# A change to a kernel

A Trainium2 kernel in raw Bass. Each change is traced through the code before it is run; then its result is given, and at the end why.

## The inputs

The reference program's inputs, by name, type and shape:

~~~text
x: float32 [6250, 32]
src: int32 [106250]
dst: int32 [106250]
edge_attr_3: float32 [106250, 3]
L0_gnn_g: float32 [32, 192]
L0_gnn_mu: float32 [6, 3]
L0_gnn_sigma: float32 [6, 3]
L0_gnn_root: float32 [32, 32]
L0_gnn_bias: float32 [32]
L1_gnn_W1_l: float32 [32, 64]
L1_gnn_b1: float32 [64]
L1_gnn_W1_r: float32 [32, 64]
L1_gnn_W2_l: float32 [64, 32]
L1_gnn_b2: float32 [32]
L1_gnn_W2_r: float32 [64, 32]
L2_gnn_stn1_w: float32 [125, 1, 64]
L2_gnn_stn1_b: float32 [64]
L2_gnn_stn2_w: float32 [125, 64, 64]
L2_gnn_stn2_b: float32 [64]
L2_gnn_stn3_w: float32 [64, 64]
L2_gnn_stn3_b: float32 [64]
L2_gnn_stn4_w: float32 [64, 3]
L2_gnn_stn4_b: float32 [3]
L2_gnn_conv_w: float32 [125, 32, 32]
L2_gnn_conv_b: float32 [32]
L3_gnn_W_l_in: float32 [64, 32]
L3_gnn_b_l_in: float32 [64]
L3_gnn_W_r_in: float32 [64, 32]
L3_gnn_W_l_out: float32 [32, 64]
L3_gnn_b_l_out: float32 [32]
L3_gnn_W_r_out: float32 [32, 64]
~~~

## The kernel

This version passes the check below. Parts that the changes do not touch are left out, as marked.

~~~python
from contextlib import ExitStack
import numpy as np
import concourse.bass as bass
from concourse import mybir
F32 = mybir.dt.float32
I32 = mybir.dt.int32
I16 = mybir.dt.int16
BF16 = mybir.dt.bfloat16
F16 = mybir.dt.float16
ALU = mybir.AluOpType
ACT = mybir.ActivationFunctionType
AX = mybir.AxisListType
ENG = mybir.EngineType
ds = bass.ds
P = 128
N = 6250
E = 106250
C = 32
NB = -(-N // P)
NP = NB * P
EP, EJ = P, 832
# ... lines 22 to 28 left out
G = 4
R = 4
STEP = G * R
TILES_N = -(-((E + NB * (P - 1)) // P) // STEP) * STEP
# ... lines 33 to 35 left out
RUN = 8
PAYW = RUN // 2 + 1
QUADS = P // RUN
TILES_D = -(-((E + (RUN - 1) * NB * NB + NB * (P - RUN)) // P + 1) // STEP) * STEP
UBD = 6
NTD = -(-((E + (RUN - 1) * NB * NB + NB * (P - RUN)) // P + 1) // (UBD * G))
assert NTD * UBD * G <= TILES_D
DSETS = TILES_D * QUADS // P
SSETS = -(-(((E + (RUN - 1) * NB * NB) // RUN + NB * (P - 1)) // P + 1) // 16) * 16
RUNW = 112
assert NT * TURN == TILES_N and NT % 2 == 0
CELLS = 64
TILES_C = -(-((E + CELLS * (P - 1)) // P) // STEP) * STEP
TD = TILES_D + STEP
TC = TILES_C + G
AW = C + 1
PER_BANK = 512 // AW
ABANKS = -(-NB // PER_BANK)
PER_BANK2 = 512 // (2 * AW)
ABANKS2 = -(-NB // PER_BANK2)
MQ = 8
MAPLEN = MQ * P
assert max(TILES_C, TILES_N, TILES_D, SSETS) <= MAPLEN
KS, KD = 5, 3
KW = KS ** KD
KG = 6
XW = KG * C
FAR = float(1 << 20)
RLOC, RSRC, RDLOC, RATT, RFRAC, RROWR, RROWC, RBLK, RW = 0, 1, 2, 3, 6, 9, 10, 11, 12
MSRC, MLOC, MATT, MGAU, MFRAC, MROWR, MROWC, META = 0, 1, 2, 5, 11, 14, 15, 16
DREC = XW + META
SRC, LOC, ATT, NEWP, FRAC, ROWR, ROWC, DW = 0, 1, 2, 5, 8, 11, 12, 13
# ... lines 68 to 71 left out
def build(nc, A, out, debug=None):
    ctx = ExitStack()
    with ctx:
        uniq = [0]
        def sb_in(c, name, shape, dt=F32):
            uniq[0] += 1
            return c.enter_context(nc.sbuf_tensor(f"{name}_{uniq[0]}", shape, dt))
        phase_sems = []
        def sem_in(c, name):
            uniq[0] += 1
            phase_sems.append(nc.alloc_semaphore(f"{name}_{uniq[0]}"))
            return phase_sems[-1]
# ... lines 84 to 87 left out
        def dram(name, shape, dt=F32):
            return nc.dram_tensor(name, shape, dt).ap()
# ... lines 90 to 96 stand in the diff
        src_d = dram("src_d", (P * TILES_D,))
        run_ids = dram("run_ids", (P * SSETS, PAYW))
        loc_s = dram("loc_s", (SSETS * RUN * P,), BF16)
        F1, F2 = 64, 32
        cell1 = dram("cell1", (P * TC, F1 + 4))
# ... lines 102 to 104 left out
        iota_f = sb_in(ctx, "iota_f", [P, P])
        ident = sb_in(ctx, "ident", [P, P])
        ident_b = sb_in(ctx, "ident_b", [P, P], BF16)
        before = sb_in(ctx, "before", [P, P])
        ones = sb_in(ctx, "ones", [P, P])
        lane_c = sb_in(ctx, "lane_c", [P, 1])
# ... lines 111 to 114 left out
        maps = {k: sb_in(ctx, f"maps_{k}", [1, tiles], I32) for k, tiles in (
# ... lines 116 to 119 left out
        tick = nc.alloc_semaphore("tick")
        def bcast(ap, shape):
            return ap.to_broadcast(shape)
        def sort_bases(then, c, totals):
            tot_i, nt, st, endt = c["tot_i"], c["nt"], c["st"], c["endt"]
            bins = totals.shape[-1]
            then(nc.vector.tensor_scalar(tot_i[:, :], totals, float(P - 1), None, ALU.add))
            then(nc.vector.tensor_scalar(tot_i[:, :], tot_i[:, :], 7, None, ALU.arith_shift_right))
            then(nc.vector.tensor_copy(nt[:, :], tot_i[:, :]))
# ... lines 129 to 134 stand in the diff
            then(nc.vector.tensor_tensor(cmp[:, :, B], bcast(endt[:, B].unsqueeze(1), [P, MQ, bins]),
                                         bcast(tau[:, :].unsqueeze(2), [P, MQ, bins]), ALU.is_le))
            then(nc.vector.tensor_reduce(tb[:, :], cmp[:, :, B], AX.X, ALU.add))
            then(nc.vector.tensor_scalar(tb[:, :], tb[:, :], float(bins - 1), None, ALU.min))
            if tag[0] == "c":
                then(nc.vector.tensor_copy(tbi[:, :], tb[:, :]))
                then(nc.vector.tensor_scalar(c["d0"][:, :], tbi[:, :], 4, None, ALU.arith_shift_right))
                then(nc.vector.tensor_scalar(c["d1"][:, :], tbi[:, :], 2, None, ALU.arith_shift_right))
# ... lines 143 to 160 stand in the diff
        def count_bins(v, c, key, bins):
            marks = c["marks"]
            for b in range(bins):
                if b >= 2:
                    v.wait_ge(c["counted"], b - 1)
                nc.vector.tensor_scalar(marks[b % 2][:, :], key, iota_f[:, b:b + 1], None, ALU.is_equal).then_inc(c["marked"], 1)
            nc.vector.memset(c["rank"][:, :], NOWHERE).then_inc(c["kept"], 1)
# ... lines 168 to 178 left out
        def keep_ranks(v, then, c, key, bins, tiles, row_out):
            marks, rank, pos, lane, half = c["marks"], c["rank"], c["pos"], c["lane"], c["rank"].shape[1] // 2
            def keep(b):
                v.wait_ge(c["ranked"], b + 1)
                v.wait_ge(c["kept"], b + 1)
# ... lines 184 to 226 left out
        def rank_pe(pe, c, bins):
            marks, half = c["marks"], c["rank"].shape[1] // 2
            pe.wait_ge(c["carried"], 1)
            for b in range(bins):
                pe.wait_ge(c["marked"], bins + b + 1)
                if b >= 2:
                    pe.wait_ge(c["kept"], b)
                for h in range(2):
                    at = ps[:, 4 + 2 * (b % 2) + h, 0:half]
# ... lines 236 to 239 left out
        def sort_pe(pe, c, bins):
            count_pe(pe, c, bins)
            pe.wait_ge(c["spread"], 1)
# ... lines 243 to 256 stand in the diff
            s["marks"] = [sb_in(c, f"mark{n}", [P, cols], BF16) for n in range(2)]
            s["parts"] = sb_in(c, "parts", [P, cols], F16)
# ... lines 259 to 270 left out
        def sort_consts(then, s):
# ... lines 272 to 276 left out
            then(nc.vector.tensor_tensor(s["twice"][:, :], ident[:, 0:CELLS], ident[:, CELLS:P], ALU.add))
            then(nc.vector.scalar_tensor_tensor(out=place[:, :], in0=ident[:, 0:CELLS], scalar=float(P), in1=ident[:, CELLS:P],
# ... lines 279 to 285 stand in the diff
        def cells_dve(then, pseudo, i0, frac, key):
            then(nc.vector.tensor_scalar(frac, pseudo, float(KS - 1), None, ALU.mult))
            then(nc.vector.tensor_scalar(i0, frac, 1.0, None, ALU.is_ge))
            then(nc.vector.scalar_tensor_tensor(out=i0, in0=frac, scalar=2.0, in1=i0, op0=ALU.is_ge, op1=ALU.add))
            then(nc.vector.scalar_tensor_tensor(out=i0, in0=frac, scalar=3.0, in1=i0, op0=ALU.is_ge, op1=ALU.add))
# ... lines 291 to 296 left out
        def chain(v, sem):
            at = [0]
            def then(ins):
                at[0] += 1
                ins.then_inc(sem, 1)
                v.wait_ge(sem, at[0])
# ... lines 303 to 332 left out
        def blank_tables(eng, sem, tables):
            parts, filled = 8, 0
            for table, pad, tiles in tables:
                groups = tiles // 2
                view = table.rearrange("(p t u) w -> p t (u w)", p=P, u=2)
# ... lines 338 to 351 left out
        with ExitStack() as c:
            src_i = sb_in(c, "src_i", [EP, EJ], I32)
            dst_i = sb_in(c, "dst_i", [EP, EJ], I32)
            att = sb_in(c, "att", [EP, EJ, 3])
            key = sb_in(c, "key", [EP, EJ])
# ... lines 357 to 409 left out
                def _(pool):
                    nc.gpsimd.iota(iota_i[:, :], [[1, P]], 0, 0).then_inc(s_io, 1)
                    nc.gpsimd.iota(lane_i[:, :], [[0, 1]], 0, 1).then_inc(s_io, 1)
                    nc.gpsimd.iota(tau_i[:, :], [[1, MQ]], 0, MQ).then_inc(s_io, 1)
                @block.tensor
                def _(pe):
                    sort_pe(pe, srt["r"], 50)
                    sort_pe(pe, srt["c1"], CELLS)
# ... lines 418 to 484 left out
                def _(act):
                    scatter_feed(act, rings, rec_n[:, :, RROWR], rec_n[:, :, :], 0, True)
                    act.wait_ge(s_var, 1)
                    nc.scalar.activation(std[:, :], var[:, :], ACT.Sqrt).then_inc(s_std, 1)
                    with act.Fori(1, NTURN) as i:
                        scatter_feed(act, rings, rec_n[:, :, RROWR], rec_n[:, :, :], i, False)
                @block.gpsimd
                def _(pool):
                    scatter_pool(pool, rings, rec_r, P * TILES_N)
# ... lines 494 to 560 left out
        NI, NID = TILES_N // STEP, TILES_D // STEP
# ... lines 562 to 568 left out
        def one_hot(oh, rec, t, word):
            return hot_of(oh, rec[:, ds(t, G), word])
        def block_ids(eng, key, t, top, count=G):
            _, ids = nc.values_load_multi_w_load_instructions(
                maps[key][0:1, ds(t, count)], engines=[eng], min_val=0, max_val=top,
                skip_runtime_bounds_check_because="the map's entries are bounded where it is made")
            return ids
        def place_by_runs(row_d):
            COLS = TILES_N
# ... lines 578 to 596 left out
                    def _(sp):
                        sp.dma_start(rec_s[:, :, :].rearrange("p t w -> p (t w)"), rec_r.rearrange("(p t) w -> p (t w)", p=P)).then_inc(s_ld, 16)
                        sp.dma_start(tb_i[:, :], map_dram["r"].rearrange("(p q) -> p q", q=MQ)).then_inc(s_ld, 16)
                        sp.dma_start(map_i[:, :], bcast(map_dram["r"].unsqueeze(0), [CELLS, MAPLEN])).then_inc(s_ld, 16)
                        sort_sp(sp, w, "d", "d")
                        sort_sp(sp, w2, "s", "s")
                        sp.wait_ge(s_ld, 48)
# ... lines 604 to 684 left out
        def split_planes(then, to, rows, rest, t=None):
# ... lines 686 to 700 left out
        def layer_norm(hT, kept=None, planes=None):
# ... lines 702 to 758 left out
                    def _(sp):
                        sp.wait_ge(s_h, 1)
# ... lines 761 to 777 left out
        def send_runs(planes):
            W = RUNW
            RING = 4
            UNROLL = 16
            HU = UNROLL // 2
# ... lines 783 to 787 left out
            with ExitStack() as c:
                loc, hot = sb_in(c, "loc", [P, 2, HU, RUN * P], BF16), sb_in(c, "hot", [P, RING, RUN * P], BF16)
# ... lines 790 to 792 left out
                s_hot, s_pick, s_fill, s_idx = (sem_in(c, n) for n in ("hot", "picked", "filled", "indexed"))
                with nc.Block() as block:
# ... lines 795 to 829 left out
                    def _(act):
                        def body(i, first):
                            for m in range(UNROLL):
                                k, u = i * UNROLL + m, m // HU
                                if m % HU == 0:
                                    if not first:
                                        act.wait_ge(sent[u], 16 * HU * i)
                                    nc.scalar.copy(idx[:, u, :], to_run[:, ds(i * UNROLL + m, HU)]).then_inc(s_idx, 1)
                                act.wait_ge(s_pick, k + 1 + RING)
                                nc.scalar.copy(rec[:, m, :].bitcast(BF16).rearrange("p (h w) -> p h w", h=2),
                                               ps[:, 2 * (m % RING):2 * (m % RING) + 2, 0:HR * W]).then_inc(s_fill, 1)
                        turns(act, TURNS, body)
                    @block.gpsimd
                    def _(pool):
                        last_row = nc.gpsimd.to_reg(DSETS * P - 1)
                        with pool.Fori(0, TURNS) as i:
                            for m in range(UNROLL):
                                u = m // HU
                                if m % HU == 0:
                                    pool.wait_ge(s_idx, 2 * i + u + 1)
                                    nc.gpsimd.sem_inc(tick, 1)
                                if m % 2 == 0:
                                    pool.wait_ge(s_fill, i * UNROLL + m + 2 + RING)
                                    nc.gpsimd.sem_inc(tick, 1)
# ... lines 854 to 856 left out
                                    bounds_check=last_row, oob_is_err=False).then_inc(sent[u], 16)
                        for u in range(2):
# ... lines 859 to 993 stand in the diff
                for b in range(DSETS):
# ... lines 995 to 999 left out
        def source_runs(pay, idx):
# ... lines 1001 to 1004 left out
            with ExitStack() as c:
# ... lines 1006 to 1008 left out
                loc, none = sb_in(c, "loc", [P, DSETS, RUN]), sb_in(c, "none", [P, DSETS, RUN])
                number, number_f = sb_in(c, "number", [P, DSETS], I32), sb_in(c, "number_f", [P, DSETS])
                map_i, of_tile = (h1[0:CELLS, MAPLEN * n:MAPLEN * n + TILES_D] for n in (1, 2))
                map_i = map_i.bitcast(I32)
                sel, shift = sb_in(c, "sel", [P, CH, CELLS]), sb_in(c, "shift", [P, DSETS])
                quads = sb_in(c, "quads", [CELLS, 2, CH * RUN, QUADS])
                locs, loc_tile = sb_in(c, "locs", [P, TILES_D]), sb_in(c, "loc_tile", [P, 8, P], BF16)
# ... lines 1016 to 1027 stand in the diff
                        sp.dma_start(runs[:, :, :], src_d.rearrange("(b p i) -> p b i", p=P, i=RUN)).then_inc(s_io, 16)
                        sp.wait_ge(s_empty, 2)
                        sp.dma_start(run_ids.rearrange("(p b) w -> p (b w)", p=P), empty[:, :, :].rearrange("p b w -> p (b w)")).then_inc(s_far, 16)
                        sp.wait_ge(s_loc_kept, 1)
                        sp.dma_start(loc_d.rearrange("(q p l) -> p q l", q=8, l=P), loc_tile[0:QT, :, :]).then_inc(s_locs_out, 16)
                        sp.wait_ge(s_io, 32)
# ... lines 1034 to 1039 stand in the diff
                    @block.tensor
                    def _(pe):
# ... lines 1042 to 1045 left out
                        pe.wait_ge(s_locs, 1)
                        for q in range(8):
                            tr = nc.tensor.transpose(ps[0:QT, 6 + q // 4, (q % 4) * P:(q % 4 + 1) * P], locs[:, q * QT:(q + 1) * QT], ident[:, :])
                        tr.then_inc(s_loc_turned, 1)
                        pe.wait_ge(s_kept, 1)
# ... lines 1051 to 1060 left out
                    def _(act):
                        act.wait_ge(s_tile, 1)
                        for ch, (b0, nb) in enumerate(chunks):
                            if ch >= 2:
                                act.wait_ge(s_shift, ch - 1)
                            nc.scalar.copy(quads[:, ch % 2, 0:nb * RUN, :],
                                           bcast(of_tile[:, b0 * RUN:(b0 + nb) * RUN].unsqueeze(2), [CELLS, nb * RUN, QUADS])).then_inc(s_quads, 1)
# ... lines 1068 to 1118 left out
                    def _(sp):
                        sp.dma_start(back[:, :, :], run_ids.rearrange("(b p) w -> p b w", p=P)).then_inc(s_io, 16)
                        sp.wait_ge(s_kept, 1)
                        sp.dma_start(loc_s.rearrange("(q r p) -> r q p", r=P, p=P), by_set[:, :, :]).then_inc(s_io, 16)
                        sp.wait_ge(s_io, 32)
# ... lines 1124 to 1134 left out
                    def _(pe):
                        pe.wait_ge(s_loc, 1)
                        for q in range(FULL_Q):
                            tr = nc.tensor.transpose(turned[:, q * P:(q + 1) * P], loc[:, q * P:(q + 1) * P], ident_b[:, :])
                        tr.then_inc(s_turned, 1)
# ... lines 1140 to 1143 left out
        def product(bank, rows, terms, sem=None):
# ... lines 1145 to 1153 left out
        def turn(bank, y, rows, sem):
            for j in range(7):
                tr = nc.tensor.transpose(ps[:, bank, j * rows:(j + 1) * rows], y[0:rows, j * P:(j + 1) * P], ident[0:rows, 0:rows])
            tr.then_inc(sem, 1)
# ... lines 1158 to 1164 left out
        def post_hidden(acc, h_nm, mean, wl, wr, b_in, vl, vr, b_out, planes, t_nm=None):
# ... lines 1166 to 1254 left out
        def post_rows(acc, mean, bias=None):
# ... lines 1256 to 1260 left out
                    def _(sp):
                        if bias is not None:
                            sp.dma_start(b_row[:, :], bcast(bias.unsqueeze(0), [P, C])).then_inc(s_b, 16)
                            sp.wait_ge(s_b, 16)
# ... lines 1265 to 1320 left out
                def then(ins):
                    at[0] += 1
                    ins.then_inc(k, 1)
                    v.wait_ge(k, 4 * ch + at[0])
# ... lines 1325 to 1342 left out
                    def _(sp):
                        sp.wait_ge(s_z, 2)
                        for to, what in ((bt[:, :], column(b1)), (w3[:, :], w_in), (b3[:, :], column(b_in)), (w4[:, 0:KD], w_out),
                                         (b4[:, 0:KD], bcast(b_out.unsqueeze(0), [P, KD]))):
                            sp.dma_start(to, what).then_inc(s_w, 16)
                        sp.wait_ge(s_w, 80)
# ... lines 1349 to 1369 left out
                    def _(act):
                        for e in range(2 * NCH):
                            act.wait_ge(s_low, e + 1)
                            nc.scalar.activation(low[:, :], low[:, :], ACT.Exp).then_inc(s_exp, 1)
# ... lines 1374 to 1838 left out
                s_hot = sem_in(c, "hot")
# ... lines 1840 to 1846 left out
                def through_zeros(first):
                    for q in range(ABANKS2):
                        mm = nc.tensor.matmul(ps[:, q, :], zero[:, 0:P], zero[:, :], start=first, stop=not first)
                    return mm
                with nc.Block() as block:
                    @block.sync
                    def _(sp):
                        with sp.Fori(0, TURNS) as i:
                            for m in range(UNROLL):
                                k, n = i * UNROLL + m, m % RING
                                sp.wait_ge(s_sum, k + 1)
                                sp.dma_start(got[:, n, :, :].rearrange("p g w -> p (g w)"), view[:, ds(k * G * W, G * W)]).then_inc(s_got[n], 16)
                    @block.scalar
                    def _(act):
                        with act.Fori(0, TURNS) as i:
                            for m in range(UNROLL):
                                k, n = i * UNROLL + m, m % RING
                                act.wait_ge(s_got[n], 16 * (2 * i + m // RING + 1))
                                nc.scalar.copy(part[:, n, :, 0, :], got[:, n, :, :]).then_inc(s_msg, 1)
# ... lines 1866 to 1908 left out
        def sum_messages(msgs, F, acc, beside):
            W = F + 1
            PITCH = 2 * AW
            RING = 10
            UNROLL = 2 * RING
# ... lines 1914 to 1925 left out
                def through_zeros(first):
                    for q in range(ABANKS2):
                        mm = nc.tensor.matmul(ps[:, q, :], zero[:, 0:P], zero[:, :], start=first, stop=not first)
                    return mm
                with nc.Block() as block:
                    @block.sync
                    def _(sp):
                        with sp.Fori(0, TURNS) as i:
                            for m in range(UNROLL):
                                k, n = i * UNROLL + m, m % RING
                                sp.wait_ge(s_sum, k + 1)
                                sp.dma_start(got[:, n, :, :].rearrange("p g w -> p (g w)"), view[:, ds(k * G * W, G * W)]).then_inc(s_got[n], 16)
                    @block.scalar
                    def _(act):
                        beside["act"](act)
                    @block.gpsimd
                    def _(pool):
                        beside["pool"](pool)
# ... lines 1944 to 1982 left out
            s["hot"], s["turned"], s["copied"], s["picked"] = (sem_in(c, n) for n in ("hot", "turned", "copied", "picked"))
# ... lines 1984 to 1991 left out
                    tr = nc.tensor.transpose(ps[:, m % 2, g * P:(g + 1) * P], s["oh"][:, m, g, :], ident[:, :])
# ... lines 1993 to 1995 left out
            nc.tensor.sem_inc(s["picked"], R)
# ... lines 1997 to 2025 left out
                    def _(sp):
                        load_weights(sp, s_w)
                        blank_tables(sp, s_blank, blank)
                    @block.vector
                    def _(v):
                        pick_hot(v, s, 0, 0, 0)
                        with v.Fori(0, NID) as i:
                            for n in range(R):
                                pick_hot(v, s, i * R + n + 1, i * STEP + (n + 1) * G, (n + 1) % R)
                    @block.tensor
                    def _(pe):
                        nc.tensor.sem_inc(filled, R)
                        pick_pe(pe, s, nodes, F, pitch, filled)
# ... lines 2039 to 2217 left out
        def place_cells(blank):
            T = slice(0, TILES_D)
            with ExitStack() as c:
                w = sort_own(c, sort_shared(c, TILES_D))
                i0, key, key_b = sb_in(c, "i0", [P, TILES_D, KD]), sb_in(c, "key", [P, TILES_D]), sb_in(c, "key_b", [P, TILES_D], BF16)
                k, s_blank = sem_in(c, "chain"), sem_in(c, "blanked")
                with nc.Block() as block:
                    @block.sync
                    def _(sp):
                        sort_sp(sp, w, "c2", "c")
                    @block.scalar
                    def _(act):
                        blank_tables(act, s_blank, blank)
                    @block.tensor
                    def _(pe):
                        sort_pe(pe, w, CELLS)
                    @block.vector
                    def _(v):
                        then = chain(v, k)
                        sort_consts(then, w)
                        new = rd[:, T, NEWP:NEWP + KD]
# ... lines 2239 to 2249 left out
        with ExitStack() as d:
            acc = sb_in(d, "acc", [KW + 1, NP])
            source_order_pass(acc, A["L2_gnn_stn1_w"].rearrange("k a o -> (k a) o"), A["L2_gnn_stn1_b"], h1[:, :], row_d)
# ... lines 2253 to 2258 stand in the diff
                for c2 in range(2):
                    sp.dma_start(w_sb[c2 * F1:(c2 + 1) * F1, 0:(KW - 1) * F1].rearrange("i (k o) -> i k o", o=F1),
                                 A["L2_gnn_stn2_w"][c2:c2 + KW - 1].rearrange("k i o -> i k o")).then_inc(sem, 16)
            acc = sb_in(d, "acc", [P, NB, AW])
# ... lines 2263 to 2266 left out
        with ExitStack() as c:
            acc_nm, t_nm = sb_in(c, "acc_nm", [P, NB, AW]), sb_in(c, "t_nm", [P, NB * 4])
            h_nm = sb_in(c, "h_rows", [P, NB, C + 1])
            planes = sb_in(c, "planes", [P, NB, RUNW], BF16)
            layer_norm(None, h_nm, planes)
            next_phase()
            with ExitStack() as d:
# ... lines 2274 to 2277 left out
                sums = sb_in(d, "sums", [P, NB, F1 + 1])
# ... lines 2279 to 2294 left out
        with ExitStack() as c:
# ... lines 2296 to 2311 left out
            with ExitStack() as d:
                acc = sb_in(d, "acc", [P, NB, AW])
# ... lines 2314 to 2316 left out
        with ExitStack() as c:
            acc_nm, h_nm = sb_in(c, "acc_nm", [P, NB, AW]), sb_in(c, "h_rows", [P, NB, C + 1])
            planes = sb_in(c, "planes", [P, NB, RUNW], BF16)
# ... lines 2320 to 2331 left out
            s_out = sem_in(c, "stored")
            with nc.Block() as block:
                @block.sync
                def _(sp):
                    full = N // P
                    sp.dma_start(out[0:full * P, :].rearrange("(b p) f -> p b f", p=P), x_nm[:, 0:full, :]).then_inc(s_out, 16)
                    sp.dma_start(out[full * P:N, :], x_nm[0:N - full * P, full, :]).then_inc(s_out, 16)
                    sp.wait_ge(s_out, 32)
# ... lines 2340 to 2360 left out
~~~

## The check

Each version is built for the chip and then run in the instruction-level simulator with its race detector on. The run must end, and the outputs must be finite and agree with the reference within bounds. A version can fail by a data race, a semaphore race, a deadlock, NaN or inf, wrong values, a read of memory that it has not written, or a refusal by the build. The simulator fills memory that was never written with NaN and refuses most reads of bytes that still belong to an earlier tile.

## Change 1, to the kernel above

~~~diff
--- before.py
+++ after.py
@@ -90,7 +90,7 @@
         ps = ctx.enter_context(nc.psum_tensor("ps", [P, 8, 512], F32))
         rec_d = dram("rec_d", (P * TILES_D, DREC))
         rec_r = dram("rec_r", (P * TILES_N, RW))
-        map_dram = {k: dram(f"map_{k}", (MAPLEN,), I32) for k in ("d", "da", "r", "ra", "s", "c1", "c2")}
+        map_dram = {k: dram(f"map_{k}", (MAPLEN,), I32) for k in ("d", "da", "db", "r", "ra", "s", "c1", "c2")}
         QW = C + 1 + 4
         run_rows = dram("run_rows", (P * TILES_D, RUNW // 2))
         loc_d = dram("loc_d", (P * TILES_D,), BF16)
@@ -129,6 +129,17 @@
             then(nc.vector.tensor_tensor_scan(out=endt[:, :], data0=ones[:, 0:bins], data1=nt[:, :], initial=0.0,
                                               op0=ALU.mult, op1=ALU.add))
             then(nc.vector.tensor_tensor(st[:, :], endt[:, :], nt[:, :], ALU.subtract))
+        def psum_address(then, c, tb, to, sets):
+            up = c["up"]
+            per, banks = (PER_BANK2, ABANKS2) if sets == 2 else (PER_BANK, ABANKS)
+            then(nc.vector.tensor_scalar(up[:, :], tb[:, :], float(per), None, ALU.is_ge))
+            for q in range(2, banks):
+                then(nc.vector.scalar_tensor_tensor(out=up[:, :], in0=tb[:, :], scalar=float(q * per), in1=up[:, :],
+                                                    op0=ALU.is_ge, op1=ALU.add))
+            then(nc.vector.tensor_scalar(up[:, :], up[:, :], float(512 - per * sets * AW), None, ALU.mult))
+            then(nc.vector.scalar_tensor_tensor(out=up[:, :], in0=tb[:, :], scalar=float(sets * AW), in1=up[:, :],
+                                                op0=ALU.mult, op1=ALU.add))
+            then(nc.vector.tensor_copy(to[:, :], up[:, :]))
         def sort_map(then, c, tag, bins):
             B, endt = slice(0, bins), c["endt"]
             cmp, tb, tbi = c["cmp"], c["tb"], c["tbi"]
@@ -143,18 +154,11 @@
                 then(nc.vector.scalar_tensor_tensor(out=tb[:, :], in0=c["d0"][:, :], scalar=5.0, in1=tb[:, :],
                                                     op0=ALU.mult, op1=ALU.add))
                 then(nc.vector.tensor_tensor(tb[:, :], tb[:, :], c["d1"][:, :], ALU.add))
-            elif tag != "s":
-                tba, up = c["tba"], c["up"]
-                sets = 2 if tag == "r" else 1
-                per, banks = (PER_BANK2, ABANKS2) if sets == 2 else (PER_BANK, ABANKS)
-                then(nc.vector.tensor_scalar(up[:, :], tb[:, :], float(per), None, ALU.is_ge))
-                for q in range(2, banks):
-                    then(nc.vector.scalar_tensor_tensor(out=up[:, :], in0=tb[:, :], scalar=float(q * per), in1=up[:, :],
-                                                        op0=ALU.is_ge, op1=ALU.add))
-                then(nc.vector.tensor_scalar(up[:, :], up[:, :], float(512 - per * sets * AW), None, ALU.mult))
-                then(nc.vector.scalar_tensor_tensor(out=up[:, :], in0=tb[:, :], scalar=float(sets * AW), in1=up[:, :],
-                                                    op0=ALU.mult, op1=ALU.add))
-                then(nc.vector.tensor_copy(tba[:, :], up[:, :]))
+            elif tag == "r":
+                psum_address(then, c, tb, c["tba"], 2)
+            elif tag == "d":
+                psum_address(then, c, tb, c["tba"], 1)
+                psum_address(then, c, tb, c["tbb"], 2)
             nc.vector.tensor_copy(tbi[:, :], tb[:, :]).then_inc(c["mapped"], 1)
         def halves_of(t):
             return t.rearrange("p (h j) -> p h j", h=2)
@@ -243,14 +247,15 @@
             nc.tensor.matmul(ps[:, 2, 0:CELLS], ones[0:CELLS, :], c["diag"][:, :], start=True, stop=True).then_inc(c["summed"], 1)
             rank_pe(pe, c, bins)
         def sort_sp(sp, c, tag, key):
-            made = [(tag, key, c["tbi"])] + ([(tag + "a", key + "a", c["tba"])] if tag in ("r", "d") else [])
+            made = [(tag, c["tbi"])] + ([(tag + "a", c["tba"])] if tag in ("r", "d") else []) + ([("db", c["tbb"])] if tag == "d" else [])
+            kept = [(tag, key)] + ([(tag + "a", key + "a")] if tag in ("r", "d") else [])
             sp.wait_ge(c["mapped"], 1)
-            for t, _, m in made:
+            for t, m in made:
                 sp.dma_start(map_dram[t].rearrange("(p q) -> p q", q=MQ), m[:, :]).then_inc(c["stored"], 16)
             sp.wait_ge(c["stored"], 16 * len(made))
-            for t, to, _ in made:
+            for t, to in kept:
                 sp.dma_start(maps[to][:, :], map_dram[t][0:maps[to].shape[1]].rearrange("(a q) -> a q", a=1)).then_inc(c["stored"], 16)
-            sp.wait_ge(c["stored"], 32 * len(made))
+            sp.wait_ge(c["stored"], 16 * (len(made) + len(kept)))
         def sort_shared(c, cols):
             s = {k: sb_in(c, k, [P, cols]) for k in ("rank", "total", "seen")}
             s["pos"], s["lane"] = sb_in(c, "pos", [P, cols], I32), sb_in(c, "lane", [P, cols], I32)
@@ -279,7 +284,7 @@
                                                 op0=ALU.mult, op1=ALU.add))
         def sort_own(c, shared):
             s = dict(shared)
-            s["tbi"], s["tba"] = sb_in(c, "tbi", [P, MQ], I32), sb_in(c, "tba", [P, MQ], I32)
+            s["tbi"], s["tba"], s["tbb"] = (sb_in(c, k, [P, MQ], I32) for k in ("tbi", "tba", "tbb"))
             s.update({k: sem_in(c, k) for k in ("marked", "counted", "kept", "spread", "summed", "carried", "ranked",
                                                 "mapped", "stored")})
             return s
@@ -859,135 +864,164 @@
                             pool.wait_ge(sent[u], 16 * HU * TURNS)
         def sum_runs(acc, planes=None):
             W = RUNW
+            GS = 8
+            RING = 6
+            TURNS = TILES_D // (GS * RING)
+            HALF_TURN = RING // 2
+            K = TURNS * RING
+            PAIR = 2 * AW
+            assert TURNS * RING * GS == TILES_D
             view = run_rows.rearrange("(t p) w -> p t w", p=P)
-            sums = ps[:, 0:ABANKS, :].rearrange("p b n -> p (b n)")
+            sums = ps[:, 0:ABANKS2, :].rearrange("p b n -> p (b n)")
             with ExitStack() as c:
-                got, oh = sb_in(c, "got", [P, R, G, W // 2]), sb_in(c, "oh", [P, R, G, P], BF16)
+                got, oh = sb_in(c, "got", [P, RING, GS, W // 2]), sb_in(c, "oh", [P, RING, GS, P], BF16)
                 zero = sb_in(c, "zero", [P, 512], BF16)
-                part = [got[:, n, :, :].bitcast(BF16) for n in range(R)]
-                s_got = [sem_in(c, f"got{n}") for n in range(R)]
+                part = [got[:, n, :, :].bitcast(BF16) for n in range(RING)]
+                s_got = [sem_in(c, f"got{n}") for n in range(RING)]
                 s_hot, s_sum, s_closed, s_zero, s_kept = (sem_in(c, n) for n in ("hot", "summed", "closed", "zeroed", "kept"))
                 if planes is not None:
-                    table = sb_in(c, "table", [P, ABANKS * 512], BF16)
+                    table = sb_in(c, "table", [P, ABANKS2 * 512], BF16)
                     s_table = sem_in(c, "table")
-                    loc, node_hot = sb_in(c, "loc", [P, R, G * P], BF16), sb_in(c, "node_hot", [P, R, G * P], BF16)
-                    both = sb_in(c, "both", [P, R, G, 2, KD])
-                    s_loc = [sem_in(c, f"loc{n}") for n in range(R)]
-                    s_node, s_pick, s_here, s_there, s_new = (sem_in(c, n) for n in ("node_hot", "picked", "here", "there", "new"))
+                    loc, node_hot = sb_in(c, "loc", [P, RING, GS * P], BF16), sb_in(c, "node_hot", [P, RING, GS * P], BF16)
+                    here, there = (sb_in(c, n, [P, RING, GS, KD]) for n in ("here", "there"))
+                    s_loc = [sem_in(c, f"loc{n}") for n in range(RING)]
+                    s_node, s_pick, s_here, s_part, s_there, s_with, s_new = (sem_in(c, n) for n in (
+                        "node_hot", "picked", "here", "there_part", "there", "with_here", "new"))
                 def through_zeros(first):
-                    for q in range(ABANKS):
+                    for q in range(ABANKS2):
                         mm = nc.tensor.matmul(ps[:, q, :], zero[:, 0:P], zero[:, :], start=first, stop=not first)
                     return mm
                 with nc.Block() as block:
                     @block.sync
                     def _(sp):
-                        with sp.Fori(0, NID) as i:
-                            for n in range(R):
-                                k, t = i * R + n, i * STEP + n * G
+                        with sp.Fori(0, TURNS) as i:
+                            for n in range(RING):
+                                k = i * RING + n
                                 if planes is not None:
-                                    sp.wait_ge(s_node, k + 1)
-                                    sp.dma_start(loc[:, n, :], bcast(loc_d[ds(t * P, G * P)].unsqueeze(0), [P, G * P])).then_inc(s_loc[n], 16)
                                     sp.wait_ge(s_there, k + 1)
                                 sp.wait_ge(s_sum, k + 1)
-                                sp.dma_start(got[:, n, :, :], view[:, ds(t, G), :]).then_inc(s_got[n], 16)
+                                sp.dma_start(got[:, n, :, :], view[:, ds(k * GS, GS), :]).then_inc(s_got[n], 16)
                     @block.scalar
                     def _(act):
                         if planes is None:
                             return
-                        for q in range(ABANKS):
-                            b0, nb = q * PER_BANK, min(PER_BANK, NB - q * PER_BANK)
-                            nc.scalar.copy(table[:, q * 512:q * 512 + nb * AW].rearrange("p (b w) -> p b w", w=AW)[:, :, 0:12],
+                        for q in range(ABANKS2):
+                            b0, nb = q * PER_BANK2, min(PER_BANK2, NB - q * PER_BANK2)
+                            nc.scalar.copy(table[:, q * 512:q * 512 + nb * PAIR].rearrange("p (b w) -> p b w", w=PAIR)[:, :, 0:12],
                                            planes[:, b0:b0 + nb, 3 * AW:3 * AW + 12]).then_inc(s_table, 1)
+                        with act.Fori(0, TURNS) as i:
+                            for n in range(RING):
+                                k = i * RING + n
+                                act.wait_ge(s_pick, k + 1)
+                                nc.scalar.dma_start(loc[:, n, :], bcast(loc_d[ds(k * GS * P, GS * P)].unsqueeze(0),
+                                                                        [P, GS * P])).then_inc(s_loc[n], 16)
                     @block.tensor
                     def _(pe):
-                        def pick(i, n, at):
-                            k = i * R + n
-                            pe.wait_ge(s_node, k + 1 + R)
-                            pe.wait_ge(s_here, k + 1)
-                            for g in range(G):
-                                mm = nc.tensor.matmul(ps[:, 6 + n % 2, g * 12:(g + 1) * 12], node_hot[:, n, g * P:(g + 1) * P],
-                                                      table[:, ds(at[g], 12)], start=True, stop=True)
-                            mm.then_inc(s_pick, 1)
-                        def turn(i, last):
-                            at = block_ids(ENG.PE, "da", i * STEP, ABANKS * 512 - AW, STEP if last or planes is None else STEP + G)
-                            for n in range(R):
-                                k = i * R + n
-                                if planes is not None and not (last and n == R - 1):
-                                    pick(i + (n + 1) // R, (n + 1) % R, at[(n + 1) * G:(n + 2) * G])
+                        pe.wait_ge(s_zero, 1)
+                        through_zeros(True)
+                        nc.tensor.sem_inc(s_sum, RING)
+                        if planes is not None:
+                            nc.tensor.sem_inc(s_pick, RING)
+                            pe.wait_ge(s_table, ABANKS2)
+                        with pe.Fori(0, TURNS) as i:
+                            for n in range(RING):
+                                k, of = i * RING + n, n % HALF_TURN * GS
+                                if n % HALF_TURN == 0:
+                                    at = block_ids(ENG.PE, "db", k * GS, ABANKS2 * 512 - PAIR, HALF_TURN * GS)
+                                if planes is not None:
+                                    pe.wait_ge(s_node, k + 1)
+                                    pe.wait_ge(s_here, k + 1)
+                                    for g in range(GS):
+                                        mm = nc.tensor.matmul(ps[:, 7, g * 12:(g + 1) * 12],
+                                                              node_hot[:, n, g * P:(g + 1) * P], table[:, ds(at[of + g], 12)],
+                                                              start=True, stop=True)
+                                    mm.then_inc(s_pick, 1)
                                 pe.wait_ge(s_got[n], 16 * (i + 1))
                                 pe.wait_ge(s_hot, k + 1)
-                                for g in range(G):
-                                    for q in range(3):
-                                        mm = nc.tensor.matmul(sums[:, ds(at[n * G + g], AW)], oh[:, n, g, :], part[n][:, g, q * AW:(q + 1) * AW],
-                                                              start=False, stop=False)
+                                for g in range(GS):
+                                    nc.tensor.matmul(sums[:, ds(at[of + g], PAIR)], oh[:, n, g, :], part[n][:, g, 0:PAIR],
+                                                     start=False, stop=False)
+                                    mm = nc.tensor.matmul(sums[:, ds(at[of + g], AW)], oh[:, n, g, :], part[n][:, g, PAIR:PAIR + AW],
+                                                          start=False, stop=False)
                                 mm.then_inc(s_sum, 1)
-                        pe.wait_ge(s_zero, 1)
-                        through_zeros(True)
-                        nc.tensor.sem_inc(s_sum, R)
-                        if planes is not None:
-                            nc.tensor.sem_inc(s_pick, R)
-                            pe.wait_ge(s_table, ABANKS)
-                            pick(0, 0, block_ids(ENG.PE, "da", 0, ABANKS * 512 - AW))
-                        with pe.Fori(0, NID - 1) as i:
-                            turn(i, False)
-                        turn(NID - 1, True)
-                        pe.wait_ge(s_sum, NID * R + R)
+                        pe.wait_ge(s_sum, K + RING)
                         through_zeros(False).then_inc(s_closed, 1)
                     @block.vector
                     def _(v):
-                        def node(i, n):
-                            k = i * R + n
-                            v.wait_ge(s_loc[n], 16 * (i + 1))
-                            v.wait_ge(s_pick, k + 1)
-                            nc.vector.tensor_scalar(node_hot[:, n, :], loc[:, n, :], lane_c[:, 0:1], None, ALU.is_equal).then_inc(s_node, 1)
-                        def hot(i, n):
-                            v.wait_ge(s_sum, i * R + n + 1)
-                            one_hot(oh[:, n, :, :], rd, i * STEP + n * G, LOC).then_inc(s_hot, 1)
-                        def coordinates(i, n):
-                            k = i * R + n
-                            v.wait_ge(s_new, 2 * i + 2)
-                            v.wait_ge(s_got[n], 16 * (i + 1))
-                            nc.vector.tensor_reduce(both[:, n, :, 1, :],
-                                                    part[n][:, :, 3 * AW:3 * AW + 12].rearrange("p g (q f) -> p g f q", q=3)[:, :, 0:KD, :],
-                                                    AX.X, ALU.add).then_inc(s_there, 1)
-                            v.wait_ge(s_pick, k + 1 + R)
-                            nc.vector.tensor_reduce(both[:, n, :, 0, :],
-                                                    ps[:, 6 + n % 2, 0:G * 12].rearrange("p (g q f) -> p g f q", g=G, q=3)[:, :, 0:KD, :],
+                        def hots(i, n):
+                            k = i * RING + n
+                            if planes is not None:
+                                v.wait_ge(s_loc[n], 16 * (i + 1))
+                                v.wait_ge(s_pick, k + 1)
+                                nc.vector.tensor_scalar(node_hot[:, n, :], loc[:, n, :], lane_c[:, 0:1], None, ALU.is_equal).then_inc(s_node, 1)
+                            v.wait_ge(s_sum, k + 1)
+                            nc.vector.tensor_tensor(oh[:, n, :, :], bcast(iota_f[:, :].unsqueeze(1), [P, GS, P]),
+                                                    bcast(rd[:, ds(k * GS, GS), LOC].unsqueeze(2), [P, GS, P]), ALU.is_equal).then_inc(s_hot, 1)
+                        def keep_here(i, n):
+                            k = i * RING + n
+                            v.wait_ge(s_pick, k + 1 + RING)
+                            v.wait_ge(s_with, k + 1)
+                            nc.vector.tensor_reduce(here[:, n, :, :],
+                                                    ps[:, 7, 0:GS * 12].rearrange("p (g q f) -> p g f q", g=GS, q=3)[:, :, 0:KD, :],
                                                     AX.X, ALU.add).then_inc(s_here, 1)
-                            if n == R - 1:
-                                new, att = (rd[:, ds(i * STEP, STEP), w:w + KD] for w in (NEWP, ATT))
-                                here, there = (both[:, :, :, q, :].rearrange("p r g f -> p (r g) f") for q in range(2))
-                                v.wait_ge(s_here, k + 3)
-                                nc.vector.tensor_tensor(new, here, att, ALU.add).then_inc(s_new, 1)
-                                v.wait_ge(s_new, 2 * i + 3)
-                                v.wait_ge(s_there, k + 1 + R)
-                                nc.vector.tensor_tensor(new, new, there, ALU.subtract).then_inc(s_new, 1)
-                        def turn(i, last):
-                            for n in range(R):
-                                if planes is not None and not (last and n >= R - 2):
-                                    node(i + (n + 2) // R, (n + 2) % R)
-                                if not (last and n == R - 1):
-                                    hot(i + (n + 1) // R, (n + 1) % R)
-                                if planes is not None:
-                                    coordinates(i, n)
                         nc.vector.memset(zero[:, :], 0.0).then_inc(s_zero, 1)
-                        if planes is not None:
-                            nc.vector.sem_inc(s_node, R)
-                            nc.vector.sem_inc(s_here, 2)
-                            nc.vector.sem_inc(s_there, R)
-                            nc.vector.sem_inc(s_new, 2)
-                            node(0, 0)
-                            node(0, 1)
-                        hot(0, 0)
-                        with v.Fori(0, NID - 1) as i:
-                            turn(i, False)
-                        turn(NID - 1, True)
+                        if planes is None:
+                            with v.Fori(0, TURNS) as i:
+                                for n in range(RING):
+                                    hots(i, n)
+                        else:
+                            AHEAD = 3
+                            def turn(i, last):
+                                for n in range(RING):
+                                    keep_here(i, n)
+                                    if not last or n + AHEAD < RING:
+                                        hots(i + (n + AHEAD) // RING, (n + AHEAD) % RING)
+                            nc.vector.sem_inc(s_here, 1)
+                            for n in range(AHEAD):
+                                hots(0, n)
+                            with v.Fori(0, TURNS - 1) as i:
+                                turn(i, False)
+                            turn(TURNS - 1, True)
                         v.wait_ge(s_closed, 1)
-                        for q in range(ABANKS):
-                            nb = min(PER_BANK, NB - q * PER_BANK)
-                            nc.vector.tensor_copy(acc[:, q * PER_BANK:q * PER_BANK + nb, :],
-                                                  ps[:, q, 0:nb * AW].rearrange("p (b w) -> p b w", w=AW)).then_inc(s_kept, 1)
-                        v.wait_ge(s_kept, ABANKS)
+                        for q in range(ABANKS2):
+                            nb = min(PER_BANK2, NB - q * PER_BANK2)
+                            nc.vector.tensor_copy(acc[:, q * PER_BANK2:q * PER_BANK2 + nb, :],
+                                                  ps[:, q, 0:nb * PAIR].rearrange("p (b w) -> p b w", w=PAIR)[:, :, 0:AW]).then_inc(s_kept, 1)
+                        for q in range(ABANKS2):
+                            nb = min(PER_BANK2, NB - q * PER_BANK2)
+                            to = acc[:, q * PER_BANK2:q * PER_BANK2 + nb, :]
+                            v.wait_ge(s_kept, q + 1)
+                            nc.vector.tensor_tensor(to, to, ps[:, q, 0:nb * PAIR].rearrange("p (b w) -> p b w", w=PAIR)[:, :, AW:PAIR],
+                                                    ALU.add).then_inc(s_kept, 1)
+                        v.wait_ge(s_kept, 2 * ABANKS2)
+                    @block.gpsimd
+                    def _(pool):
+                        if planes is None:
+                            return
+                        nc.gpsimd.sem_inc(s_there, RING)
+                        nc.gpsimd.sem_inc(s_part, RING)
+                        nc.gpsimd.sem_inc(s_with, RING)
+                        nc.gpsimd.sem_inc(s_new, 1)
+                        with pool.Fori(0, TURNS) as i:
+                            for n in range(RING):
+                                k = i * RING + n
+                                new, att = (rd[:, ds(k * GS, GS), w:w + KD] for w in (NEWP, ATT))
+                                pool.wait_ge(s_got[n], 16 * (i + 1))
+                                pool.wait_ge(s_new, k + 1)
+                                nc.gpsimd.sem_inc(tick, 1)
+                                hi, mid, lo = (part[n][:, :, 3 * AW + 4 * q:3 * AW + 4 * q + KD] for q in range(3))
+                                nc.gpsimd.tensor_tensor(there[:, n, :, :], hi, mid, ALU.add).then_inc(s_part, 1)
+                                pool.wait_ge(s_part, k + 1 + RING)
+                                nc.gpsimd.sem_inc(tick, 1)
+                                nc.gpsimd.tensor_tensor(there[:, n, :, :], there[:, n, :, :], lo, ALU.add).then_inc(s_there, 1)
+                                pool.wait_ge(s_here, k + 2)
+                                nc.gpsimd.sem_inc(tick, 1)
+                                nc.gpsimd.tensor_tensor(new, here[:, n, :, :], att, ALU.add).then_inc(s_with, 1)
+                                pool.wait_ge(s_with, k + 1 + RING)
+                                pool.wait_ge(s_there, k + 1 + RING)
+                                nc.gpsimd.sem_inc(tick, 1)
+                                nc.gpsimd.tensor_tensor(new, new, there[:, n, :, :], ALU.subtract).then_inc(s_new, 1)
+                        pool.wait_ge(s_new, K + 1)
         def job_send_ids(pay, idx, sent, blank, s_blank):
             def pool(eng):
                 last_row = nc.gpsimd.to_reg(P * SSETS - 1)
@@ -1016,12 +1050,14 @@
                 empty = sb_in(c, "empty", [P, SSETS, PAYW])
                 k, s_srcs, s_turned, s_kept, s_io, s_ld, s_num, s_tile, s_shift, s_took, s_empty, s_far, s_quads = (sem_in(c, n) for n in (
                     "chain", "srcs", "turned", "kept", "stored", "loaded", "number", "of_tile", "shift", "taken", "emptied", "far", "quads"))
-                s_locs, s_loc_turned, s_loc_kept, s_locs_out = (sem_in(c, n) for n in ("locs", "locs_turned", "locs_kept", "locs_stored"))
+                s_locs, s_loc_turned, s_loc_kept, s_locs_out, s_map = (sem_in(c, n) for n in (
+                    "locs", "locs_turned", "locs_kept", "locs_stored", "map_loaded"))
                 OFF = 3 * 512
                 with nc.Block() as block:
                     @block.sync
                     def _(sp):
                         sp.dma_start(map_i, bcast(map_dram["d"][0:TILES_D].unsqueeze(0), [CELLS, TILES_D])).then_inc(s_ld, 16)
+                        sp.dma_start(maps["db"][:, :], map_dram["db"][0:TILES_D].rearrange("(a q) -> a q", a=1)).then_inc(s_map, 16)
                         sp.wait_ge(s_kept, 1)
                         sp.dma_start(src_d.rearrange("(q p l) -> p q l", q=8, l=P), by_tile[0:QT, :, :]).then_inc(s_io, 16)
                         sp.wait_ge(s_io, 16)
@@ -1034,6 +1070,7 @@
                         sp.wait_ge(s_ld, 16)
                         sp.wait_ge(s_far, 16)
                         sp.wait_ge(s_locs_out, 16)
+                        sp.wait_ge(s_map, 16)
                     @block.gpsimd
                     def _(pool):
                         nc.gpsimd.iota(number[:, :], [[P, DSETS]], 0, 1).then_inc(s_num, 1)
@@ -2253,6 +2290,7 @@
         early.close()
         next_phase()
         rd = sb_in(ctx, "rd", [P, TD, DW])
+        maps["db"] = sb_in(ctx, "maps_db", [1, TILES_D], I32)
         with ExitStack() as d:
             w_sb = sb_in(d, "w_stn2", [P, WS * F1])
             def load_weights(sp, sem):
~~~

### Trace

1. The hunks, in order.
- `map_dram` gains "db", `MAPLEN` int32 in DRAM.
- `psum_address` is the old address code made a function; it uses `c["up"]`.
- `sort_map` calls it once for "r" and twice for "d" (`tba`, `tbb`).
- `sort_sp` stores `tbb` and recounts the waits on `stored`.
- `sort_own` allocates `tbb`.
- `sum_runs` is rewritten: GS=8, RING=6, sums in banks 0..ABANKS2-1, picks in bank 7 alone, `loc` loads on the ACT queue, coordinate arithmetic on GpSimd, new semaphores `s_part`, `s_with`.
- `source_runs` loads `maps["db"]` on `s_map` and waits for it.
- `maps["db"]` is allocated after `rd`.

2. Constants. NB=49, AW=33, PAIR=66, PER_BANK2=7, ABANKS2=7. TILES_D: 106250+7·2401+49·120=128937; //128=1007; +1=1008, a multiple of 16. TURNS=1008/48=21, K=126, and the assert holds. The last load is `ds(1000, 8)`, inside 1008. The last `block_ids` call is at k=123: entries 984..1007 of a 1008-entry map. Sums take banks 0..6 and picks 96 columns of bank 7, so the two are disjoint.

3. The map. For block 48 with sets=2: up=6, times 512−462=50, gives 300; 48·66+300=3468=6·512+6·66. The bound 3584−66=3518 covers it, and 3468+66 ends at column 462 of bank 6. Both calls reuse `up`, each step through `then`, and the `tbb` copy is waited on before the instruction that raises `mapped`. For "d", `sort_sp` issues 3 stores, waits 48, issues 2 loads, waits 80; both waits need every DMA issued so far. For "r" the values are 32 and 64, as before. `maps["db"]` is written in `source_runs`, closed by `sp.wait_ge(s_map, 16)`. The lines that order the calls of `source_runs` and `sum_runs` are left out.

4. Ring of `got`. SP waits `s_there >= k+1` and `s_sum >= k+1`; both start at 6. For k=6 the value 7 means that GpSimd's read of `lo` and PE's matmuls of trip 0 are complete. The `hi`, `mid` read precedes it through `pool.wait_ge(s_part, k + 1 + RING)`. Each slot has its own `s_got[n]` with one DMA in flight. For k=125, value 126 names trip 119, slot 5 in both cases. The ring is closed.

5. Ring of `loc`. The old load was guarded by `sp.wait_ge(s_node, k + 1)` with a preload. The new one waits `act.wait_ge(s_pick, k + 1)`, preload 6. Does that cover VectorE's read of `loc[:, n]`? At k=6, `s_pick >= 7` means pick 0 completed; pick 0 waited `s_node >= 1`, raised by the instruction that reads slot 0. The order holds through PE. `node_hot` slot reuse waits on the same value, and `oh` on `s_sum >= k+1`. `s_node` and `s_hot` have no preload, so PE's waits for k+1 name trip k. ACT is a legal DMA issuer.

6. Bank 7, now single. Pick k waits `s_here >= k+1`, preload 1. Pick 0 passes at 1; pick 1 needs 2, the completion of `keep_here` 0; pick 125 needs 126, `keep_here` 124. `keep_here` k waits `s_pick >= k+7`, pick k. Eight matmuls with `start=True` share the bank; the Trainium skill, "PSUM — Partial Sum Buffer", states that such a matmul clears written-bits and not data, and none of them accumulates. All columns read are written. Writer and reader alternate strictly.

7. `here` and `there`. `keep_here` k waits `s_with >= k+1`, preload 6, so at k=6 GpSimd's read of slot 0 is complete. GpSimd waits `s_here >= k+2`, which with preload 1 is `keep_here` k. The write of `there[n]` waits `s_new >= k+1`, preload 1, the subtract of trip k−1, which itself followed earlier trips by the same chain. The subtract waits `s_with` and `s_there` at k+7, its own two producers. Every GpSimd operand is SBUF: `part`, `there`, `here`, `rd`. `hi`, `mid`, `lo` are columns 99..101, 103..105, 107..109, the words that the old rearrange `(q f)` with f=4 summed. GpSimd writes `rd` words 5..7 while VectorE reads word 1: disjoint bytes. The final wait is 127 = 1+126.

8. Can the queues lock? PE issues zeros, preloads, waits `s_table >= 7` (seven copies, ahead of ACT's loop). ACT loads `loc` 0..5 on the preload. VectorE runs `hots` 0..2, then `keep_here` 0, which needs pick 0, which needs `s_node >= 1`: met. In trip k VectorE runs `hots` k+3, needing pick k−3, sums k−3 and `loc` k+3 (issued after pick k−3). All are older work. Pick k+1 needs `hots` k+1, issued two trips earlier. In the last turn `hots` runs for n+3<6, ending at 125. PE's final wait is 126+6=132. No cycle appears, and the `planes is None` path uses only `s_sum`, `s_hot`, `s_got`.

9. Accumulation. `through_zeros(True)` writes zeros over banks 0..6 and sets all bits; later matmuls use `start=False`. Columns at..at+65 receive planes 0 and 1, and plane 2 (columns 66..98 of `part`) adds onto at..at+32. The two overlap, but the Trainium skill, "TensorE: Matmul & The Clock Gate", states that matmuls start and end in program order. The picks' bit clearing stays in bank 7. After `s_closed`, seven copies take the first halves; add q waits `s_kept >= q+1`, its own copy, since the first seven increments come from the copies in queue order; each add has one PSUM input. The result is again the sum of three planes.

10. `table`. Copy q writes 12 columns at pitch 66 from q·512; block 48 lands at 3468, the address in "db". Picks read `ds(at, 12)`, written words only; the gaps are never addressed.

11. Build resources. Per partition with planes: `got` 10752, `oh` 12288, `loc` 12288, `node_hot` 12288, `table` 7168, `zero` 1024 bytes, about 55 KiB against about 21 KiB before; `maps["db"]` adds 4032 bytes for the rest of the kernel, and `tbb` 32 per sort. The other live allocations are left out, so no total can be formed. `block_ids` loads 24 values per call, against 20 before, twice per loop body; the Trainium skill does not say how many registers PE has. `HALF_TURN` splits what would be 48 into two loads.

12. Weighing. Every new ring has a wait whose number matches its producer on the first, middle and last trips, addresses agree between map, table and sums, and no printed operand breaks an engine rule. The riskiest new access is the single pick bank 7, closed by `pe.wait_ge(s_here, k + 1)` with preload 1; next is the `loc` reload, closed through `s_pick`. The remaining exposure is a build refusal over registers or SBUF, which the printed lines do not establish. The version is expected to pass.

Verdict before the run: it passes the check (chance of passing: 66 in 100).

### Result

The version passed the check. It also gave the right result on a Trainium2 chip.

## Why change 1 passed

A near version failed with a data race:

~~~text
PsumBankConflict: PSUM bank conflict (core 0): DVE READ(ps) and the earlier PE WRITE(ps) both use PSUM bank 7, partitions 0-31, and nothing orders them: the earlier instruction is PE instruction #18366 and engine DVE is only synchronized with PE instructions through #18342.
Prior Instruction I-22989 :  PE Matmult out=[dt.float32@ps_set+3796:[[4096, 128], [1, 12]]] in=[dt.bfloat16@table_514_set:R[PE_tmp_22987][[3584, 128], [1, 12]], dt.bfloat16@node_hot_517_set+1920:[[6144, 128], [1, 128]]] start_tensor_calc=True stop_tensor_calc=True tile_size=(128, 128) tile_position=(0, 0)  update:S[picked_527]++1
[cut]
~~~

From that version to this one:

~~~diff
--- before.py
+++ after.py
@@ -933,5 +933,5 @@
                                     pe.wait_ge(s_here, k + 1)
                                     for g in range(GS):
-                                        mm = nc.tensor.matmul(ps[:, 7, n % 2 * 128 + g * 12:n % 2 * 128 + (g + 1) * 12],
+                                        mm = nc.tensor.matmul(ps[:, 7, g * 12:(g + 1) * 12],
                                                               node_hot[:, n, g * P:(g + 1) * P], table[:, ds(at[of + g], 12)],
                                                               start=True, stop=True)
@@ -962,7 +962,6 @@
                             v.wait_ge(s_pick, k + 1 + RING)
                             v.wait_ge(s_with, k + 1)
-                            at = n % 2 * 128
                             nc.vector.tensor_reduce(here[:, n, :, :],
-                                                    ps[:, 7, at:at + GS * 12].rearrange("p (g q f) -> p g f q", g=GS, q=3)[:, :, 0:KD, :],
+                                                    ps[:, 7, 0:GS * 12].rearrange("p (g q f) -> p g f q", g=GS, q=3)[:, :, 0:KD, :],
                                                     AX.X, ALU.add).then_inc(s_here, 1)
                         nc.vector.memset(zero[:, :], 0.0).then_inc(s_zero, 1)
@@ -975,8 +974,8 @@
                             def turn(i, last):
                                 for n in range(RING):
+                                    keep_here(i, n)
                                     if not last or n + AHEAD < RING:
                                         hots(i + (n + AHEAD) // RING, (n + AHEAD) % RING)
-                                    keep_here(i, n)
-                            nc.vector.sem_inc(s_here, 2)
+                            nc.vector.sem_inc(s_here, 1)
                             for n in range(AHEAD):
                                 hots(0, n)
@@ -1016,5 +1015,5 @@
                                 nc.gpsimd.sem_inc(tick, 1)
                                 nc.gpsimd.tensor_tensor(there[:, n, :, :], there[:, n, :, :], lo, ALU.add).then_inc(s_there, 1)
-                                pool.wait_ge(s_here, k + 3)
+                                pool.wait_ge(s_here, k + 2)
                                 nc.gpsimd.sem_inc(tick, 1)
                                 nc.gpsimd.tensor_tensor(new, here[:, n, :, :], att, ALU.add).then_inc(s_with, 1)
~~~

The tightest place is bank 7, the only bank left for picks once the sums fill banks 0..6. PE writes it and VectorE reads it on every trip. The deciding rule comes from the Trainium skill, "PSUM — Partial Sum Buffer": two engines on one bank and quadrant collide even at disjoint columns, so the guard goes by bank, not by address.

`nc.vector.sem_inc(s_here, 1)` keeps the code right. With that preload, `pe.wait_ge(s_here, k + 1)` holds pick k until `keep_here` k−1 has completed, and `v.wait_ge(s_pick, k + 1 + RING)` holds read k until pick k has. The two alternate.

The near version preloaded 2 and split the bank by `n % 2 * 128`, so pick k+1 waited only for read k−1 and ran beside read k. The message shows that write: offset 3796 = 7·512+128+84, the last matmul (g=7) of an odd slot; `node_hot` offset 1920 = 1024+7·128 gives slot 1. The read is likely `keep_here` of slot 0 in the same turn. Message and skill page agree. The old kernel also preloaded 2, but alternated banks with `6 + n % 2`. GpSimd's `k + 2` follows the smaller preload.

The trace in hindsight. One clause is false: step 8 says that the `planes is None` path uses only `s_sum`, `s_hot` and `s_got`, but it also uses `s_zero`, `s_closed` and `s_kept`; the verdict does not rest on it. Step 6 decided it: it ran bank 7 with the preload of 1 and found strict alternation, the exact point at which the near version failed. It did not state the bank-wide collision rule that makes the alternation necessary. Step 3 rested on left-out lines for the order of `source_runs` and `sum_runs`, and step 11 left the SBUF total and the 24 loaded values per `block_ids` call open. The pass settles all three: the build accepted the kernel and no unwritten read of `maps["db"]` was reported.

To carry over. When a change folds two alternating PSUM banks into one, recount the preload of the semaphore that frees the bank: it must leave PE no trip of lead over the reader. Alternating columns inside one bank and quadrant does not double-buffer it.
